# Stacked transformer layers with expert feed-forward, attention and top-two routing

A Trainium2 kernel in raw Bass, and a series of changes to it. Each change is traced through the code, then its result is given.

The kernel runs a chain of layers over eight token groups of 512 tokens: dense expert feed-forwards, two kinds of attention, and a mixture of experts with top-two routing, with normalisations between them. Each layer is written as one program per engine: PE does matmuls and transposes into eight PSUM banks, while ACT and the DVE evacuate and activate, and together with Pool split values into fp16 high and low parts and normalise. Loops go over groups and inside them over experts, pairs or sixteen attention steps, and work on the previous group or coming units is woven into fixed steps named by `closing` and `att`. Buffers such as `P32`, `PH`, `PL`, `HH` and the PSUM banks are reused in small rings. Counted semaphores and each engine's own instruction order keep writers and readers apart.

## The inputs

The reference program's inputs, by name, type and shape:

~~~text
L0_attn_x: float32 [2, 2048, 128]
L0_attn_w_qkv: float32 [128, 384]
L0_attn_b_qkv: float32 [384]
L0_attn_w_o: float32 [128, 128]
L0_attn_b_o: float32 [128]
L0_ffn_Wg: float32 [8, 128, 512]
L0_ffn_Wu: float32 [8, 128, 512]
L0_ffn_Wd: float32 [8, 512, 128]
L1_attn_Wq: float32 [128, 512]
L1_attn_Wkv: float32 [128, 128]
L1_attn_Wo: float32 [512, 128]
L1_attn_norm_w: float32 [128]
L1_attn_norm_b: float32 [128]
L1_attn_out_norm_w: float32 [128]
L1_attn_out_norm_b: float32 [128]
L1_ffn_router_weight: float32 [128, 16]
L1_ffn_gate_up_proj: float32 [16, 128, 128]
L1_ffn_gate_up_proj_bias: float32 [16, 128]
L1_ffn_down_proj: float32 [16, 64, 128]
L1_ffn_down_proj_bias: float32 [16, 128]
~~~

## The kernel

This version passes the check below. Parts that the changes do not touch are left out, as marked.

~~~python
from contextlib import ExitStack
import concourse.bass as bass
from concourse import mybir
F32, F16, U32 = mybir.dt.float32, mybir.dt.float16, mybir.dt.uint32
ALU, ACT, AX = mybir.AluOpType, mybir.ActivationFunctionType, mybir.AxisListType
P = 128
BATCH, SEQ, C = 2, 2048, 128
STRIDE = 4
GT = SEQ // STRIDE
NG = BATCH * STRIDE
TG = GT // P
NT = NG * TG
EPS = 1e-5
E0, F0 = 8, 512
FCH = F0 // P
FSTEPS = E0 * FCH
E1, I1 = 16, 64
PAIRS = E1 // 2
LIMIT = 7.0
H0, D0 = 16, 8
HPU = 4
H1, D1 = 8, 64
USTEPS = 16
MSC = 64.0
ds = bass.ds
def program(nc, d):
    ctx = ExitStack()
    with ctx:
        def sb(name, shape, dt=F32, at=None):
            return (at or ctx).enter_context(nc.sbuf_tensor(name, shape, dt))
        def sem(name):
            return ctx.enter_context(nc.semaphore(name))
        def sems(tag, names):
            return {n: sem(f"{tag}_{n}") for n in names.split()}
        X = sb("X", [P, NT, C])
        XTH = [sb(f"XTH{i}", [P, NT * P], F16) for i in range(2)]
        XTL = [sb(f"XTL{i}", [P, NT * P], F16) for i in range(2)]
        WG = [sb(f"WG{i}", [P, E0, F0], F16) for i in range(2)]
        WU = [sb(f"WU{i}", [P, E0, F0], F16) for i in range(2)]
        WD = [sb(f"WD{i}", [P, E0, FCH, C], F16) for i in range(2)]
        MG = [sb(f"MG{i}", [P, PAIRS, 2, I1], F16) for i in range(2)]
        MU = [sb(f"MU{i}", [P, PAIRS, 2, I1], F16) for i in range(2)]
        MD = [sb(f"MD{i}", [P, PAIRS, C], F16) for i in range(2)]
        RT = [sb(f"RT{i}", [P, E1], F16) for i in range(2)]
# ... lines 45 to 52 left out
        BDR = sb("BDR", [P, C])
        BD = [sb(f"BD{i}", [P, C], F16) for i in range(2)]
        BG = sb("BG", [P, PAIRS])
        BU = sb("BU", [P, PAIRS])
# ... lines 57 to 61 left out
        ONW = sb("ONW", [P, C])
        ONB = sb("ONB", [P, C])
        NW = sb("NW", [P, 1])
        NB = sb("NB", [P, 1])
# ... lines 66 to 68 left out
        MASK = sb("MASK", [P, HPU])
        SEL = sb("SEL", [P, PAIRS, 2, I1], F16)
        IOTA = sb("IOTA", [P, E1])
        SPARE = [sb(f"SPARE{i}", [P, 2]) for i in range(2)]
        NHALF = sb("NHALF", [P, TG])
        BST = sb("BST", [P, TG, 6])
        MV = sb("MV", [P, TG, 2])
        VE = sb("VE", [P, TG])
        RS = sb("RS", [P, TG])
        XN = sb("XN", [P, TG, C])
        XA = sb("XA", [P, GT])
        YT = sb("YT", [P, GT])
        PS = ctx.enter_context(nc.psum_tensor("PS", [P, 8, 512], F32))
        early = ExitStack()
        WST = sb("WST", [P, 4, 3, F0], F32, early)
        RGU = sb("RGU", [P, E1, 2 * I1], F32, early)
        RMD = sb("RMD", [P, PAIRS, C], F32, early)
        RRT = sb("RRT", [P, E1], F32, early)
        RQKV = sb("RQKV", [P, 3, H0 // HPU, 32], F32, early)
# ... lines 88 to 92 left out
        SG = sb("SG", [P, 2, GT], F32, steps)
        H32 = sb("H32", [P, 4, GT], F32, steps)
        HH = sb("HH", [P, 4, GT], F16, steps)
        HL = sb("HL", [P, 4, GT], F16, steps)
# ... lines 97 to 99 left out
        GM = sb("GM", [P, 2, GT], F32, moe)
        UM = sb("UM", [P, 2, GT], F32, moe)
        UC = sb("UC", [P, 2, GT], F32, moe)
        AM = sb("AM", [P, 2, GT], F32, moe)
        S2 = sb("S2", [80, NG * GT], F16, moe)
        LG = sb("LG", [P, TG, E1], F32, moe)
        T8 = sb("T8", [P, TG, 8], F32, moe)
        I8 = sb("I8", [P, TG, 8], U32, moe)
        IF = sb("IF", [P, TG, 2], F32, moe)
        DL = sb("DL", [P, TG], F32, moe)
        TH = sb("TH", [P, TG], F32, moe)
        W12 = sb("W12", [P, 2, TG], F32, moe)
        SA = sb("SA", [P, 2, TG, E1], F32, moe)
        SC = sb("SC", [P, TG, E1], F32, moe)
# ... lines 114 to 116 left out
        QA = sb("QA", [P, 4, GT], F16, late)
        QB = sb("QB", [96, 4, GT], F16, late)
        P32 = sb("P32", [P, 4, GT], F32, late)
        PH = sb("PH", [P, 8, GT], F16, late)
        PL = sb("PL", [P, 8, GT], F16, late)
        MX = sb("MX", [P, 2, USTEPS], F32, late)
        MR = sb("MR", [P, TG], F32, late)
        MT = sb("MT", [P, TG, 32], F16, late)
        OS = sb("OS", [P, TG * (2 * D1 + 1)], F32, late)
        RC = sb("RC", [P, 16], F32, late)
        OT = sb("OT", [P, 256], F32, late)
        AO = sb("AO", [P, TG, H1 * D1], F32, late)
        AOH = sb("AOH", [P, GT], F16, late)
        AOL = sb("AOL", [P, GT], F16, late)
        ON = sb("ON", [P, TG, C], F32, late)
        only0, only1 = ExitStack(), ExitStack()
        KM = sb("KM", [P, 4, HPU, GT], F16, only0)
        KR = sb("KR", [P, GT], F16, only0)
        V0 = sb("V0", [P, 4, 4, HPU, 2 * D0 + 1], F16, only0)
        VF = sb("VF", [P, 4, 32], F32, only0)
        only0.close()
        KA = sb("KA", [P, SEQ], F16, only1)
        KB = sb("KB", [96, SEQ], F16, only1)
# ... lines 140 to 149 left out
        N_LDW = 8
        N_LDC = 17
        def x_dram(t, g):
            return t[g // STRIDE].rearrange("(i p s) c -> s p i c", p=P, s=STRIDE)[g % STRIDE]
        def nf(p, g):
            return 8 * p + g
        def nf_round(p, g, rnd):
            return 8 * p + g if p < 4 else (32 + 2 * g + rnd if p == 4 else 48 + g)
        def carry_pool():
            nc.gpsimd.tensor_tensor(SPARE[1][:, 0:1], NHALF[:, 0:1], NHALF[:, 0:1], ALU.mult)
        def carry_v():
            nc.vector.tensor_copy(SPARE[0][:, 0:1], SPARE[0][:, 1:2])
        def norm_stats(v, p, g, rnd=0):
            r = nf_round(p, g, rnd)
            for i in range(TG):
                src = XN[:, i:i + 1, :] if rnd else X[:, ds(g * TG + i, 1), :]
                nc.vector.bn_stats(BST[:, i, :], src).then_inc(fin["stats"], 1)
            v.wait_ge(fin["stats"], (r + 1) * TG)
            carry_v()
            for i in range(TG):
                nc.vector.bn_aggr(MV[:, i, :], BST[:, i, :]).then_inc(fin["agg"], 1)
        def norm_rstd(pool, p, g, rnd=0):
            r = nf_round(p, g, rnd)
            pool.wait_ge(fin["agg"], (r + 1) * TG)
            carry_pool()
            nc.gpsimd.tensor_scalar(VE[:, :], MV[:, :, 1], EPS, None, ALU.add).then_inc(fin["var"], 1)
            pool.wait_ge(fin["var"], r + 1)
            nc.gpsimd.tensor_tensor(RS[:, :], VE[:, :], NHALF[:, :], ALU.pow).then_inc(fin["rstd"], 1)
        def norm_apply(v, p, g, rnd=0):
            r = nf_round(p, g, rnd)
            v.wait_ge(fin["rstd"], r + 1)
            if not rnd and not (isinstance(g, int) and nf(p, g) == 0):
                v.wait_ge(fin["xp"], nf(p, g))
            for i in range(TG):
                src = XN[:, i:i + 1, :] if rnd else X[:, ds(g * TG + i, 1), :]
                nc.vector.tensor_scalar(XN[:, i:i + 1, :], src, MV[:, i, 0:1], RS[:, i:i + 1],
                                        ALU.subtract, ALU.mult).then_inc(fin["xn"], 1)
        def norm_xn_wait(v, p, g, rnd=0):
            v.wait_ge(fin["xn"], (nf_round(p, g, rnd) + 1) * TG)
        def norm_transpose(pe, p, g, bank):
            norm_xn_wait(pe, p, g, 1 if p == 4 else 0)
            if not (isinstance(g, int) and nf(p, g) == 0):
                pe.wait_ge(fin["xt"], nf(p, g))
            for i in range(TG):
                last = nc.tensor.transpose(PS[:, bank, i * P:(i + 1) * P], XN[:, i, :], ID32[:, :])
            last.then_inc(fin["xp"], 1)
# ... lines 196 to 205 left out
        def norm_lo(v, p, g, bank):
            v.wait_ge(fin["xthi"], nf(p, g) + 1)
            src = XA[:, :] if p == 4 else PS[:, bank, :]
            nc.vector.tensor_tensor(XTL[p % 2][:, ds(g * GT, GT)], src, XTH[p % 2][:, ds(g * GT, GT)],
                                    ALU.subtract).then_inc(fin["xt"], 1)
        def split3(out, w, x, **kw):
            start, stop = kw.pop("start", True), kw.pop("stop", True)
            nc.tensor.matmul(out, w[0], x[0], start=start, stop=False, **kw)
            nc.tensor.matmul(out, w[0], x[1], start=False, stop=False, **kw)
            return nc.tensor.matmul(out, w[1], x[0], start=False, stop=stop, **kw)
        def xt(p, g):
            return (XTH[p % 2][:, ds(g * GT, GT)], XTL[p % 2][:, ds(g * GT, GT)])
        def xt_tile(p, g, i):
            return (XTH[p % 2][:, ds(g * GT + i * P, P)], XTL[p % 2][:, ds(g * GT + i * P, P)])
        def drained(eng, p):
            eng.wait_ge(fin["xt"], nf(p, NG))
        def closing(kind):
            if kind == "ffn":
                return dict(evac=3, turn=5, add=7, stats=8, rstd=8, apply=10, tr=12, hi=14, lo=15)
            return dict(evac=4, turn=4, add=4, stats=(4, 5), apply=(5, 6), tr=6, hi=6, lo=7)
        Y_BANK, F_BANK, N_BANK, B_BANK = 4, 5, 6, 7
        def groups(eng, body):
            body(0, True, False)
            with eng.Fori(1, NG) as g:
                body(g, False, False)
            body(NG, False, True)
        def turn_y(pe, s, g):
            pe.wait_ge(s["yt"], g + 1)
            for i in range(TG):
                last = nc.tensor.transpose(PS[:, F_BANK, i * P:(i + 1) * P], YT[:, i * P:(i + 1) * P],
                                           ID32[:, :])
            last.then_inc(s["ft"], 1)
        def evac_y(a, s, g, steps_n):
            a.wait_ge(s["down"], steps_n * (g + 1))
            nc.scalar.mul(YT[:, :], PS[:, Y_BANK, :], 0.5).then_inc(s["yt"], 1)
        def add_x(v, s, g, off):
            v.wait_ge(s["ft"], g + off + 1)
            xg = X[:, ds(g * TG, TG), :].rearrange("p t c -> p (t c)")
            nc.vector.tensor_tensor(xg, xg, PS[:, F_BANK, :], ALU.add).then_inc(s["x"], 1)
        FFN_LAG = 3
        def ffn_pe(pe, s, p, off):
            k_of = closing("ffn")
            def body(g, first, tail):
                for k in range(FSTEPS if not tail else k_of["lo"] + 1):
# ... lines 250 to 263 left out
                    if (not first or k >= FFN_LAG) and (not tail or k < FFN_LAG):
                        kd = (k - FFN_LAG) % FSTEPS
                        pe.wait_ge(s["h"], n - FFN_LAG + 1)
                        if kd == 0 and not first:
                            pe.wait_ge(s["yt"], gs)
                        e, f = kd // FCH, kd % FCH
                        split3(PS[:, Y_BANK, :], (WD[0][:, e, f, :], WD[1][:, e, f, :]),
# ... lines 271 to 298 left out
        def ffn_dve(v, s, p, off):
            k_of = closing("ffn")
            def body(g, first, tail):
                for k in range(FSTEPS if not tail else k_of["lo"] + 1):
# ... lines 303 to 318 left out
                    if not first and k == k_of["stats"]:
                        v.wait_ge(s["x"], gs)
                        carry_v()
                        norm_stats(v, p + 1, g - 1)
# ... lines 323 to 327 left out
        def norms_pool(pool, p):
            with pool.Fori(0, NG) as g:
                norm_rstd(pool, p, g)
        MOE_LAG = 4
        def route_logits(pe, s, p, gx, off):
            g = gx + off
            pe.wait_ge(fin["xt"], nf(p, gx) + 1)
            if not (isinstance(g, int) and g == 0):
                pe.wait_ge(s["s2"], g)
            for i in range(TG):
                x = xt_tile(p, gx, i)
                last = split3(PS[:, F_BANK, i * E1:(i + 1) * E1], x, (RT[0][:, :], RT[1][:, :]))
            last.then_inc(s["lg"], 1)
        def route_top(v, s, g):
            v.wait_ge(s["lg"], g + 1)
            nc.vector.tensor_copy(LG[:, :, :], PS[:, F_BANK, 0:TG * E1].rearrange("p (t e) -> p t e", e=E1))\
                .then_inc(s["lgs"], 1)
            v.wait_ge(s["lgs"], g + 1)
            carry_v()
            for i in range(TG):
                nc.vector.max(T8[:, i, :], LG[:, i, :]).then_inc(s["t8"], 1)
        def route_index(v, s, g):
            v.wait_ge(s["t8"], TG * (g + 1))
            if not (isinstance(g, int) and g == 0):
                v.wait_ge(s["th"], g)
                v.wait_ge(s["sa"], g)
            nc.vector.tensor_tensor(DL[:, :], T8[:, :, 0], T8[:, :, 1], ALU.subtract).then_inc(s["dl"], 1)
            for i in range(TG):
                nc.vector.max_index(I8[:, i, :], T8[:, i, :], LG[:, i, :]).then_inc(s["i8"], 1)
            v.wait_ge(s["i8"], TG * (g + 1))
            nc.vector.tensor_copy(IF[:, :, :], I8[:, :, 0:2]).then_inc(s["ifl"], 1)
        def route_tanh(a, s, g):
            a.wait_ge(s["dl"], g + 1)
            if not (isinstance(g, int) and g == 0):
                a.wait_ge(s["w12"], 2 * g)
            nc.scalar.activation(TH[:, :], DL[:, :], ACT.Tanh, scale=0.5).then_inc(s["th"], 1)
        def route_scores(pool, s, g):
# ... lines 365 to 374 left out
                                                   W12[:, r, i:i + 1], ALU.is_equal, ALU.mult)
            last.then_inc(s["sa"], 1)
            pool.wait_ge(s["sa"], g + 1)
            nc.gpsimd.tensor_tensor(SC[:, :, :], SA[:, 0, :, :], SA[:, 1, :, :], ALU.add).then_inc(s["sc"], 1)
            pool.wait_ge(s["sc"], g + 1)
            if not (isinstance(g, int) and g == 0):
                pool.wait_ge(s["st"], g)
            carry_pool()
            nc.gpsimd.tensor_copy(S16[:, :, 0:E1], SC[:, :, :]).then_inc(s["s16h"], 1)
            pool.wait_ge(s["s16h"], g + 1)
            nc.gpsimd.tensor_tensor(S16[:, :, 64:64 + E1], SC[:, :, :], S16[:, :, 0:E1],
                                    ALU.subtract).then_inc(s["s16"], 1)
        def route_turn(pe, s, g):
            pe.wait_ge(s["s16"], g + 1)
            pe.wait_ge(s["lgs"], g + 1)
            bank = PS[0:80, F_BANK, :].bitcast(F16)
            for i in range(TG):
                last = nc.tensor.transpose(bank[:, i * P:(i + 1) * P], S16[:, i, :], ID16[:, :])
            last.then_inc(s["st"], 1)
        def route_keep(a, s, g, off):
            a.wait_ge(s["st"], g + off + 1)
            nc.scalar.copy(S2[:, ds(g * GT, GT)], PS[0:80, F_BANK, :].bitcast(F16)[:, 0:GT]).then_inc(s["s2"], 1)
        def moe_groups(eng, body):
            body(0, True, False)
            with eng.Fori(1, NG - 1) as g:
                body(g, False, False)
            body(NG - 1, False, False)
            body(NG, False, True)
        def ahead(g):
            return not (isinstance(g, int) and g + 1 >= NG)
        def moe_pe(pe, s, p, off):
            k_of = closing("moe")
            route_logits(pe, s, p, 0, off)
            route_turn(pe, s, off)
            def body(g, first, tail):
                for k in range(PAIRS if not tail else PAIRS):
                    gs = g + off
                    n = gs * PAIRS + k
                    if not tail:
                        if k == 0:
# ... lines 415 to 430 left out
                    if (not first or k >= MOE_LAG) and (not tail or k < MOE_LAG):
                        kd, gd = (k - MOE_LAG) % PAIRS, g if k >= MOE_LAG else g - 1
                        if kd == 0:
                            if not first:
                                pe.wait_ge(s["yt"], gs)
                            s2 = S2[:, ds(gd * GT, GT)]
                            for part in BD:
                                nc.tensor.matmul(PS[:, Y_BANK, :], part[0:80, :], s2, start=part is BD[0],
                                                 stop=False)
                        pe.wait_ge(s["h"], n - MOE_LAG + 1)
                        split3(PS[:, Y_BANK, :], (MD[0][:, kd, :], MD[1][:, kd, :]),
                               (HH[:, kd % 4, :], HL[:, kd % 4, :]),
                               start=False, stop=kd == PAIRS - 1).then_inc(s["down"], 1)
                    if not tail and k == 1 and ahead(g):
                        route_logits(pe, s, p, g + 1, off)
                    if not first and k == k_of["turn"]:
                        if not tail and ahead(g):
                            pe.wait_ge(s["lgs"], gs + 2)
                        turn_y(pe, s, gs - 1)
                    if not first and k == k_of["tr"]:
                        if p < 5:
                            norm_transpose(pe, p + 1, g - 1, N_BANK)
                    if not first and not tail and k == 0:
                        route_turn(pe, s, gs)
            moe_groups(pe, body)
        def moe_act(a, s, p, off):
            k_of = closing("moe")
            route_tanh(a, s, off)
            route_keep(a, s, 0, off)
            def body(g, first, tail):
                for k in range(PAIRS):
                    gs = g + off
                    n = gs * PAIRS + k
                    if not first and k == k_of["evac"]:
                        evac_y(a, s, gs - 1, PAIRS)
                    if not tail:
                        a.wait_ge(s["gu"], n + 1)
                        if not (first and k < 2):
                            a.wait_ge(s["uc"], n - 1)
                        nc.scalar.activation(UM[:, k % 2, :], PS[:, 2 + k % 2, :], ACT.Identity,
                                             bias=BU1[:, k:k + 1]).then_inc(s["u"], 1)
                    if (not first or k >= 2) and (not tail or k < 2):
                        a.wait_ge(s["prod"], n - 1)
                        if not (first and k < 6):
                            a.wait_ge(s["down"], n - 5)
                        nc.scalar.copy(HH[:, (k - 2) % 4, :], H32[:, k % 2, :]).then_inc(s["hi"], 1)
                    if not tail:
                        a.wait_ge(s["g"], n + 1)
                        if not (first and k < 2):
                            a.wait_ge(s["a"], n - 1)
                        nc.scalar.activation(SG[:, k % 2, :], GM[:, k % 2, :], ACT.Gelu_apprx_sigmoid)\
                            .then_inc(s["sg"], 1)
                    if not tail and k == 3 and ahead(g):
                        route_tanh(a, s, gs + 1)
                    if not first and k == k_of["hi"] and p < 5:
                        norm_hi(a, p + 1, g - 1, N_BANK)
                    if not first and not tail and k == 0:
                        route_keep(a, s, g, off)
            moe_groups(a, body)
        def moe_pool(pool, s, p, off):
            k_of = closing("moe")
            route_scores(pool, s, off)
            def body(g, first, tail):
                for k in range(PAIRS):
                    gs = g + off
                    n = gs * PAIRS + k
                    if (not first or k >= 2) and (not tail or k < 2):
                        pool.wait_ge(s["hi"], n - 1)
# ... lines 499 to 502 left out
                    for rnd in range(2):
                        if not first and k == k_of["stats"][rnd] and p < 5:
                            norm_rstd(pool, p + 1, g - 1, rnd)
                    if not tail and k == 5 and ahead(g):
                        route_scores(pool, s, gs + 1)
            moe_groups(pool, body)
        def moe_dve(v, s, p, off):
# ... lines 510 to 512 left out
            def body(g, first, tail):
                for k in range(PAIRS):
                    gs = g + off
                    n = gs * PAIRS + k
                    one_back = (not first or k >= 1) and (not tail or k < 1)
                    two_back = (not first or k >= 2) and (not tail or k < 2)
# ... lines 519 to 537 left out
                    if one_back:
                        v.wait_ge(s["sg"], n)
                        v.wait_ge(s["uc"], n)
                        nc.vector.tensor_tensor(AM[:, (k - 1) % 2, :], SG[:, (k - 1) % 2, :],
                                                UC[:, (k - 1) % 2, :],
                                                ALU.mult).then_inc(s["a"], 1)
                    if not tail and k == 2 and ahead(g):
                        route_top(v, s, gs + 1)
                    if not tail and k == 3 and ahead(g):
                        route_index(v, s, gs + 1)
                    if not first and k == k_of["add"]:
                        add_x(v, s, g - 1, off)
                    if not first and k == k_of["stats"][0] and p < 5:
                        v.wait_ge(s["x"], gs)
                        carry_v()
                        norm_stats(v, p + 1, g - 1)
                    if not first and k == k_of["apply"][0] and p < 5:
                        norm_apply(v, p + 1, g - 1)
                        norm_xn_wait(v, p + 1, g - 1)
                        carry_v()
                        norm_stats(v, p + 1, g - 1, 1)
                    if not first and k == k_of["apply"][1] and p < 5:
                        norm_apply(v, p + 1, g - 1, 1)
                    if not first and k == k_of["lo"] and p < 5:
                        norm_lo(v, p + 1, g - 1, N_BANK)
            moe_groups(v, body)
        S_BANK, M_BANK, O_BANK, A_BANK, W_BANK = 0, 2, 4, 6, 7
        MLEAD = 22
        AVLAG = 5
        RP = 8
        def att(kind):
            if kind == 0:
                return dict(
                    kind=0, p=1, upg=H0 // HPU, scale=float(D0) ** -0.5, groups=NG, outer=1,
                    k_pe=0, k_ev=1, q_pe=2, q_ev=3, v_pe=4, v_ev=5, m_nm=11, m_pe=12, m_ev=13,
                    o_ev=5, o_post=7, t_pe=9, t_ev=10, w_pe=11, rounds=1, tail=3,
                    x_w=1, x_s=1, st_w=1, st_s=3, ap_w=1, ap_s=7, tr_w=1, tr_s=9, hi_s=10, lo_s=11)
            return dict(
                kind=1, p=4, upg=H1, scale=float(D1) ** -0.5, groups=NG // BATCH, outer=BATCH,
                q_pe=1, q_ev=2, m_nm=11, m_pe=12, m_ev=13, o_ev=5, o_post=7,
                t_pe=9, t_ev=10, w_pe=11, rounds=H1 // 2, tail=5,
                x_w=4, x_s=0, st_w=4, st_s=6, ap_w=4, ap_s=9, tr_w=4, tr_s=11, hi_s=12, lo_s=13)
        def att_run(eng, q, body, before=None):
            def run(base):
                eng.wait_ge(fin["xt"], nf(q["p"] + 1, base))
                if before:
                    before(base)
                body(base, True, False)
                with eng.Fori(1, q["groups"] - 1) as g:
                    body(base + g, False, False)
                body(base + (q["groups"] - 1), False, True)
            if q["outer"] == 1:
                run(0)
            else:
                with eng.Fori(0, q["outer"]) as b:
                    run(b * q["groups"])
        def units(q, first, last):
            return range(-2 if first else 0, q["upg"] + (q["tail"] if last else 0))
        def live(q, uu, first, last):
            return not (first and uu < 0) and not (last and uu >= q["upg"])
        def on_act(c_):
            return c_ % 4 != 3
        def three_of(base, c_):
            return base * 3 + (3 * (c_ // 4) + min(c_ % 4 + 1, 3))
        def wait_steps(eng, q, sem3, sem1, u4, c_):
            if on_act(c_):
                eng.wait_ge(sem3, three_of(u4, c_))
            else:
                eng.wait_ge(sem1, u4 + (c_ // 4 + 1))
        def positive(q, g, uu, c_, first):
            return not (first and uu * USTEPS + c_ < 0)
        def closing_pos(q, g, uu, first, last):
            if uu < 0:
                return None
            if uu >= q["upg"]:
                return g, uu - q["upg"]
            return None if first else (g - 1, uu)
        def att_pe(pe, s, q):
            def prep_qkv0(g, uu, u, what, first):
                hg = uu % q["upg"]
                gg = g + (uu // q["upg"])
                x = xt(q["p"], gg)
                if what == "k":
# ... lines 621 to 637 left out
            def prep_q1(g, uu, u, first):
                h = uu % q["upg"]
                gg = g + (uu // q["upg"])
                if not (first and uu < 1):
                    pe.wait_ge(s["qlo"], u)
                if not (first and uu < 2):
                    pe.wait_ge(s["mrow"], u - 1)
                split3(PS[:, A_BANK, :], [w[:, h, :, :].rearrange("p r d -> p (r d)") for w in WQ1],
                       xt(q["p"], gg)).then_inc(s["qp"], 1)
            def maxima(g, uu, u, pos, first):
                m16 = u * USTEPS + pos
                if pos == 0:
                    pe.wait_ge(s["qlo"], u + 1)
                    if q["kind"] == 0:
                        pe.wait_ge(s["km"], u * HPU + HPU)
                if not (first and uu * USTEPS + pos < 2):
                    pe.wait_ge(s["mx"], m16 - 1)
                r = uu % 4
# ... lines 656 to 664 left out
            def max_rows(u, made):
                pe.wait_ge(s["nm"], u + 1)
                if made:
                    pe.wait_ge(s["vlo"] if q["kind"] == 0 else s["qlo"], u + 2)
                lo = 96 if q["kind"] == 0 else 64
                for i in range(TG):
                    last = nc.tensor.matmul(PS[lo:lo + 32, A_BANK, i * P:(i + 1) * P], MT[:, i, :], ID16[:, :],
                                            start=True, stop=True)
                last.then_inc(s["mt"], 1)
            def scores(g, uu, u, st, first):
                if st == 0:
                    pe.wait_ge(s["mrow"], u + 1)
                if positive(q, g, uu, st - 2, first):
                    if on_act(st - 2):
                        pe.wait_ge(s["pha"], three_of(u * 4, st - 2))
                    else:
                        pe.wait_ge(s["p32"], u * USTEPS + st - 1)
                r = uu % 4
                bank = PS[:, S_BANK + st % 2, :]
                if q["kind"] == 0:
                    j, kt = st // 4, st % 4
                    nc.tensor.matmul(bank, KM[:, r, j, kt * P:(kt + 1) * P], QA[:, r, :],
                                     start=True, stop=True).then_inc(s["st"], 1)
                else:
                    nc.tensor.matmul(bank, KA[:, st * P:(st + 1) * P], QA[:, r, :], start=True, stop=False)
                    nc.tensor.matmul(bank, KB[:, st * P:(st + 1) * P], QB[:, r, :], start=False,
                                     stop=True).then_inc(s["st"], 1)
            def values(g, uu, u, st, first):
                if on_act(st):
                    pe.wait_ge(s["plp"], three_of(u * 4, st))
                else:
                    pe.wait_ge(s["plv"], u * 4 + st // 4 + 1)
                r = st % RP
                if q["kind"] == 0:
                    j, kt = st // 4, st % 4
                    if st == 0 and not (first and uu < 2):
                        pe.wait_ge(s["oev"], u - 1)
                    w = 2 * D0 + 1
                    v = V0[:, uu % 4, kt, j, :]
                    for i in range(TG):
                        o = (i * HPU + j) * w
                        bank = PS[:, O_BANK + uu % 2, :]
                        nc.tensor.matmul(bank[:, o:o + w], PH[:, r, i * P:(i + 1) * P], v,
                                         start=st == 0 and i == 0, stop=False, skip_group_check=True)
                        last = nc.tensor.matmul(bank[:, o + D0:o + w], PL[:, r, i * P:(i + 1) * P], v[:, D0:w],
                                                start=False, stop=kt == 3, skip_group_check=True)
                else:
                    if st == 0 and not (first and uu < 1):
# ... lines 713 to 715 left out
                    for i in range(TG):
                        bank = PS[:, O_BANK + i // 2, :]
                        o = (i % 2) * w
                        nc.tensor.matmul(bank[:, o:o + w], PH[:, r, i * P:(i + 1) * P], v,
                                         start=st == 0 and i % 2 == 0, stop=False, skip_group_check=True)
                        last = nc.tensor.matmul(bank[:, o + D1:o + w], PL[:, r, i * P:(i + 1) * P], v[:, D1:w],
                                                start=False, stop=st == USTEPS - 1, skip_group_check=True)
                last.then_inc(s["av"], 1)
            def turn_out(gg, rnd, u_next):
                pe.wait_ge(s["post"], (gg + 1) * q["upg"])
                if q["kind"] == 0:
                    pe.wait_ge(s["vlo"], u_next)
# ... lines 728 to 733 left out
            def project_out(gg, rnd):
                pe.wait_ge(s["aolo"], gg * q["rounds"] + rnd + 1)
                if rnd == 0:
                    pe.wait_ge(fin["xt"], nf(q["p"] + 1, gg))
                w = WO0 if q["kind"] == 0 else WO1
                for i in range(TG):
                    a = [t[:, i * P:(i + 1) * P] for t in (AOH, AOL)]
                    m = [t[:, :] if q["kind"] == 0 else t[:, rnd, :] for t in w]
                    last = split3(PS[:, W_BANK, i * C:(i + 1) * C], a, m, start=rnd == 0 and i == 0,
                                  stop=rnd == q["rounds"] - 1, skip_group_check=True)
                last.then_inc(s["wo"], 1)
            def prelude1(base):
# ... lines 746 to 792 left out
        def att_act(a, s, q):
            def body(g, first, last):
                for uu in units(q, first, last):
                    u = g * q["upg"] + uu
                    for st in range(USTEPS):
                        n = uu * USTEPS + st
                        ov = uu - 1
                        if live(q, ov, first, last) and st == q["o_ev"]:
                            uo = g * q["upg"] + ov
                            a.wait_ge(s["av"], uo * USTEPS + USTEPS)
                            if not (first and ov < 1):
                                a.wait_ge(s["post"], uo)
# ... lines 805 to 828 left out
                        if live(q, uu, first, last):
# ... lines 830 to 835 left out
                            if on_act(st):
                                if positive(q, g, uu, st - RP, first):
                                    a.wait_ge(s["av"], m - (RP - 1))
                                nc.scalar.activation(PH[:, st % RP, :], PS[:, S_BANK + st % 2, :], ACT.Exp,
                                                     scale=q["scale"]).then_inc(s["pha"], 1)
                        pos = closing_pos(q, g, uu, first, last)
                        if pos:
                            gg, w = pos
                            if st == q["t_ev"] and w < q["rounds"]:
                                a.wait_ge(s["aot"], gg * q["rounds"] + w + 1)
                                if w:
                                    a.wait_ge(s["wo"], gg * q["rounds"] + w)
                                nc.scalar.copy(AOH[:, :], PS[:, A_BANK, :]).then_inc(s["aohi"], 1)
                            if w == q["tr_w"] and st == q["hi_s"]:
                                norm_hi(a, q["p"] + 1, gg, W_BANK)
            def prelude1(base):
                for i4 in range(q["groups"]):
                    gg = base + i4
                    a.wait_ge(s["kp"], gg + 1)
                    nc.scalar.copy(KA[:, ds(i4 * GT, GT)], PS[:, A_BANK, :]).then_inc(s["khi"], 1)
                    a.wait_ge(s["vp"], gg + 1)
                    nc.scalar.copy(V1[:, ds(i4 * TG, TG), D1:2 * D1],
                                   PS[:, W_BANK, 0:TG * D1].rearrange("p (t d) -> p t d", d=D1))\
                        .then_inc(s["vhi"], 1)
            att_run(a, q, body, prelude1 if q["kind"] == 1 else None)
        def att_pool(pool, s, q):
            def body(g, first, last):
                for uu in units(q, first, last):
                    u = g * q["upg"] + uu
                    for st in range(USTEPS):
                        if live(q, uu, first, last) and on_act(st):
                            pool.wait_ge(s["pha"], three_of(u * 4, st))
                            if positive(q, g, uu, st - RP, first):
                                pool.wait_ge(s["av"], u * USTEPS + (st - RP + 1))
                            nc.gpsimd.tensor_tensor(PL[:, st % RP, :], P32[:, st % 4, :], PH[:, st % RP, :],
                                                    ALU.subtract).then_inc(s["plp"], 1)
                        pos = closing_pos(q, g, uu, first, last)
                        if pos:
                            gg, w = pos
                            if q["kind"] == 1 and w == q["x_w"] and st == q["x_s"]:
                                pool.wait_ge(s["oagg"], (gg + 1) * TG)
                                carry_pool()
                                nc.gpsimd.tensor_scalar(VE[:, :], MV[:, :, 1], EPS, None, ALU.add)\
                                    .then_inc(s["ovar"], 1)
                                pool.wait_ge(s["ovar"], gg + 1)
                                nc.gpsimd.tensor_tensor(RS[:, :], VE[:, :], NHALF[:, :], ALU.pow)\
                                    .then_inc(s["orstd"], 1)
                            if w == q["st_w"] and st == q["st_s"]:
                                norm_rstd(pool, q["p"] + 1, gg)
            att_run(pool, q, body)
        def att_dve(v, s, q):
            def body(g, first, last):
                for uu in units(q, first, last):
                    u = g * q["upg"] + uu
                    for st in range(USTEPS):
                        n = uu * USTEPS + st
                        m = u * USTEPS + st
                        if live(q, uu, first, last) and not on_act(st):
                            v.wait_ge(s["p32"], m + 1)
                            if positive(q, g, uu, st - RP, first):
                                v.wait_ge(s["av"], m - (RP - 1))
                            nc.vector.tensor_copy(PH[:, st % RP, :], P32[:, st % 4, :]).then_inc(s["phv"], 1)
                        mu, mpos = (n + MLEAD - 1) // USTEPS, (n + MLEAD - 1) % USTEPS
                        if live(q, mu, first, last):
                            mi = (g * q["upg"] + mu) * USTEPS + mpos
                            v.wait_ge(s["sm"], mi + 1)
                            nc.vector.reduce_max(MX[:, mu % 2, mpos:mpos + 1], PS[:, M_BANK + mpos % 2, :],
                                                 AX.X).then_inc(s["mx"], 1)
                        if live(q, uu, first, last) and not on_act(st):
                            v.wait_ge(s["phv"], u * 4 + st // 4 + 1)
                            nc.vector.tensor_tensor(PL[:, st % RP, :], P32[:, st % 4, :], PH[:, st % RP, :],
                                                    ALU.subtract).then_inc(s["plv"], 1)
                        u1 = u + 1
                        if live(q, uu + 1, first, last) and st == q["m_nm"]:
                            v.wait_ge(s["mx"], u1 * USTEPS + USTEPS)
                            mx = MX[:, (uu + 1) % 2, :].rearrange("p (a b) -> p a b", b=4)
                            if not (first and uu + 1 < 1):
                                v.wait_ge(s["mt"], u1)
                            if q["kind"] == 0:
                                nc.vector.tensor_scalar(MT[:, :, 0:HPU].rearrange("p i j -> p j i"), mx,
                                                        -1.0 / MSC, None, ALU.mult).then_inc(s["nm"], 1)
                            else:
                                nc.vector.reduce_max(MR[:, :], mx, AX.X).then_inc(s["mr"], 1)
                                v.wait_ge(s["mr"], u1 + 1)
                                nc.vector.tensor_scalar(MT[:, :, 0], MR[:, :], -1.0 / MSC, None,
                                                        ALU.mult).then_inc(s["nm"], 1)
                        if live(q, uu + 1, first, last) and st == q["m_ev"]:
                            v.wait_ge(s["mt"], u1 + 1)
                            r = (uu + 1) % 4
# ... lines 925 to 928 left out
                        u2 = u + 2
                        if live(q, uu + 2, first, last):
                            r = (uu + 2) % 4
                            hg = (uu + 2) % q["upg"]
                            if q["kind"] == 0 and st == q["k_ev"]:
                                v.wait_ge(s["khi"], u2 + 1)
# ... lines 935 to 937 left out
                            if q["kind"] == 0 and st == q["k_ev"] + 1:
                                v.wait_ge(s["klo"], u2 + 1)
                                for j in range(HPU):
                                    nc.vector.tensor_scalar(KM[:, r, j, :], KR[:, :], MASK[:, j:j + 1], None,
                                                            ALU.mult).then_inc(s["km"], 1)
                            if q["kind"] == 0 and st == q["q_ev"]:
                                v.wait_ge(s["qhi"], u2 + 1)
                                nc.vector.scalar_tensor_tensor(
# ... lines 946 to 953 left out
                            if q["kind"] == 0 and st == q["v_ev"] + 1:
# ... lines 955 to 958 left out
                                nc.vector.tensor_tensor(V0[:, r, :, :, 0:D0], vf, V0[:, r, :, :, D0:2 * D0],
                                                        ALU.subtract).then_inc(s["vlo"], 1)
                            if q["kind"] == 1 and st == q["q_ev"]:
                                v.wait_ge(s["qhi"], u2 + 1)
                                nc.vector.tensor_copy(QB[0:64, r, :], QA[0:64, r, :])
                                nc.vector.tensor_tensor(QA[64:P, r, :], PS[64:P, A_BANK, :], QA[64:P, r, :],
                                                        ALU.subtract).then_inc(s["qlo"], 1)
                        if live(q, uu - 1, first, last) and st in (q["o_post"], q["o_post"] + 1):
# ... lines 967 to 977 left out
                            else:
                                v.wait_ge(s["rc"], uo + 1)
                                v.wait_ge(s["ot"], uo + 1)
                                if not first and uu >= 1 and (h == 0 if q["kind"] == 0 else h % 2 == 0):
                                    v.wait_ge(s["aot"], (g - 1) * q["rounds"] + (1 if q["kind"] == 0 else 1 + h // 2))
                                rc = RC[:, 0:TG * nh].rearrange("p (t o) -> p t o", o=1)\
                                    .broadcast_to([P, TG * nh, dd])
# ... lines 985 to 994 left out
                        if pos:
# ... lines 996 to 998 left out
                            def wide(t):
                                return t[:, :].rearrange("p (o c) -> p o c", o=1).broadcast_to([P, TG, C])
                            if st == q["t_ev"] and w < q["rounds"]:
                                v.wait_ge(s["aohi"], gg * q["rounds"] + w + 1)
                                nc.vector.tensor_tensor(AOL[:, :], PS[:, A_BANK, :], AOH[:, :],
                                                        ALU.subtract).then_inc(s["aolo"], 1)
                            if w == q["x_w"] and st == q["x_s"]:
                                v.wait_ge(s["wo"], (gg + 1) * q["rounds"])
                                carry_v()
                                if q["kind"] == 0:
# ... lines 1009 to 1084 left out
            def expert(e):
                w = WST[:, e % 4, :, :]
                sp.dma_start(w[:, 0, :], d["L0_ffn_Wg"][e]).then_inc(ld_e[e], 16)
                sp.dma_start(w[:, 1, :], d["L0_ffn_Wu"][e]).then_inc(ld_e[e], 16)
                sp.dma_start(w[:, 2, :].rearrange("p (f c) -> p f c", c=C),
                             d["L0_ffn_Wd"][e].rearrange("(f p) c -> p f c", p=P)).then_inc(ld_e[e], 16)
# ... lines 1091 to 1256 left out
_OUT = (BATCH, SEQ, C)
def kernel(**inputs):
# ... lines 1259 to 1263 left out
    for name, a in inputs.items():
        a = np.ascontiguousarray(a)
        arrays[f"in_{name}"] = a
        aps[name] = nc.dram_tensor(f"in_{name}", a.shape, mybir.dt.from_np(a.dtype), kind="ExternalInput").ap()
    aps["out"] = nc.dram_tensor("out_0", _OUT, F32, kind="ExternalOutput").ap()
# ... lines 1269 to 1272 left out
~~~

## The check

Each version is built for the chip and then run in the instruction-level simulator with its race detector on. The run must end, and the outputs must be finite and agree with the reference within bounds. A version can fail by a data race (a PSUM bank conflict among them), a semaphore race, a deadlock, NaN or inf, wrong values, a read of memory that it has not written, or a refusal by the build. The simulator fills memory that was never written with NaN and refuses most reads of bytes that still belong to an earlier tile.

## Change 1, to the kernel above

~~~diff
--- before.py
+++ after.py
@@ -387,6 +387,8 @@
         def route_turn(pe, s, g):
             pe.wait_ge(s["s16"], g + 1)
             pe.wait_ge(s["lgs"], g + 1)
+            if not (isinstance(g, int) and g < 2):
+                pe.wait_ge(s["x"], g - 1)
             bank = PS[0:80, F_BANK, :].bitcast(F16)
             for i in range(TG):
                 last = nc.tensor.transpose(bank[:, i * P:(i + 1) * P], S16[:, i, :], ID16[:, :])
@@ -450,8 +452,8 @@
                     if not first and k == k_of["tr"]:
                         if p < 5:
                             norm_transpose(pe, p + 1, g - 1, N_BANK)
-                    if not first and not tail and k == 0:
-                        route_turn(pe, s, gs)
+                    if not tail and k == 7 and ahead(g):
+                        route_turn(pe, s, gs + 1)
             moe_groups(pe, body)
         def moe_act(a, s, p, off):
             k_of = closing("moe")
@@ -564,6 +566,7 @@
         S_BANK, M_BANK, O_BANK, A_BANK, W_BANK = 0, 2, 4, 6, 7
         MLEAD = 22
         AVLAG = 5
+        SPLIT_LAG = 2
         RP = 8
         def att(kind):
             if kind == 0:
@@ -889,21 +892,23 @@
                     u = g * q["upg"] + uu
                     for st in range(USTEPS):
                         n = uu * USTEPS + st
-                        m = u * USTEPS + st
-                        if live(q, uu, first, last) and not on_act(st):
+                        cu, ct = (n - SPLIT_LAG) // USTEPS, (n - SPLIT_LAG) % USTEPS
+                        split_here = live(q, cu, first, last) and not on_act(ct)
+                        if split_here:
+                            m = (g * q["upg"] + cu) * USTEPS + ct
                             v.wait_ge(s["p32"], m + 1)
-                            if positive(q, g, uu, st - RP, first):
+                            if positive(q, g, cu, ct - RP, first):
                                 v.wait_ge(s["av"], m - (RP - 1))
-                            nc.vector.tensor_copy(PH[:, st % RP, :], P32[:, st % 4, :]).then_inc(s["phv"], 1)
+                            nc.vector.tensor_copy(PH[:, ct % RP, :], P32[:, ct % 4, :]).then_inc(s["phv"], 1)
                         mu, mpos = (n + MLEAD - 1) // USTEPS, (n + MLEAD - 1) % USTEPS
                         if live(q, mu, first, last):
                             mi = (g * q["upg"] + mu) * USTEPS + mpos
                             v.wait_ge(s["sm"], mi + 1)
                             nc.vector.reduce_max(MX[:, mu % 2, mpos:mpos + 1], PS[:, M_BANK + mpos % 2, :],
                                                  AX.X).then_inc(s["mx"], 1)
-                        if live(q, uu, first, last) and not on_act(st):
-                            v.wait_ge(s["phv"], u * 4 + st // 4 + 1)
-                            nc.vector.tensor_tensor(PL[:, st % RP, :], P32[:, st % 4, :], PH[:, st % RP, :],
+                        if split_here:
+                            v.wait_ge(s["phv"], (g * q["upg"] + cu) * 4 + ct // 4 + 1)
+                            nc.vector.tensor_tensor(PL[:, ct % RP, :], P32[:, ct % 4, :], PH[:, ct % RP, :],
                                                     ALU.subtract).then_inc(s["plv"], 1)
                         u1 = u + 1
                         if live(q, uu + 1, first, last) and st == q["m_nm"]:
~~~

The change issues `route_turn` for the next group at `k == 7` with an added wait on `x`, and runs the DVE's `PH`/`PL` split two steps later. Two things are to be checked: whether `F_BANK` has no pending reader at each `route_turn` and keeps its result until `route_keep`, and whether the delayed split covers every step while its `P32` slot is still intact.

In body `g` PE writes `F_BANK` with the logits of `gs + 1` at `k == 1`, `turn_y` at `k == 4` and the scores of `gs + 1` at `k == 7`. `turn_y` waits `lgs` >= `gs + 2`, so `route_top` has copied the logits. `route_turn` waits `x` >= `gs`, so `add_x` has read the `turn_y` result; body 0 has no `turn_y`. `s16` >= `gs + 2` comes from Pool at `k == 5`, which needs `st` from the previous `route_turn` and, through `hi` and `down`, PE work of `k == 3`. The scores then stay: the next `route_logits` waits `s2` >= `gs + 2`, raised by `route_keep`. Body 7 has no `route_logits`, and its `turn_y` waits for `yt`, which ACT raises at `k == 4` behind `route_keep` at `k == 0`.

Splits fall at `st` 5, 9, 13, and at `st` 1 of the next unit for `ct` 15. In a later body `cu` -1 is live; in the last body the tail serves the final unit. That makes four per unit, the count in `u * 4 + st // 4 + 1`.

`P32` slot 3 is next due for step `ct + 4`, while the split stands in DVE step `ct + 2`. Copy and subtraction share `ct`, and `plv` still rises only after the slot is read, so a wait on it keeps its meaning.

Verdict: it passes the check.

Result: the version passed the check.

## Change 2, to the kernel above

~~~diff
--- before.py
+++ after.py
@@ -574,9 +574,9 @@
                     x_w=1, x_s=1, st_w=1, st_s=3, ap_w=1, ap_s=7, tr_w=1, tr_s=9, hi_s=10, lo_s=11)
             return dict(
                 kind=1, p=4, upg=H1, scale=float(D1) ** -0.5, groups=NG // BATCH, outer=BATCH,
-                q_pe=1, q_ev=2, m_nm=11, m_pe=12, m_ev=13, o_ev=5, o_post=7,
-                t_pe=9, t_ev=10, w_pe=11, rounds=H1 // 2, tail=5,
-                x_w=4, x_s=0, st_w=4, st_s=6, ap_w=4, ap_s=9, tr_w=4, tr_s=11, hi_s=12, lo_s=13)
+                q_pe=1, q_ev=2, m_nm=11, m_pe=12, m_ev=13, o_ev=3, o_post=5,
+                t_pe=5, t_ev=6, w_pe=8, rounds=H1 // 2, tail=5,
+                x_w=3, x_s=10, st_w=4, st_s=3, ap_w=4, ap_s=7, tr_w=4, tr_s=9, hi_s=10, lo_s=11)
         def att_run(eng, q, body, before=None):
             def run(base):
                 eng.wait_ge(fin["xt"], nf(q["p"] + 1, base))
@@ -694,7 +694,7 @@
                     pe.wait_ge(s["plp"], three_of(u * 4, st))
                 else:
                     pe.wait_ge(s["plv"], u * 4 + st // 4 + 1)
-                r = st % RP
+                r = st % 4
                 if q["kind"] == 0:
                     j, kt = st // 4, st % 4
                     if st == 0 and not (first and uu < 2):
~~~

The change moves the kind-1 output evacuation, transposes, projections and closing norm to earlier steps, and makes `values` index its `PH` and `PL` slots by `st % 4`. Two things are to be checked: whether `turn_out` at step 5 can get its `post` count without PE work queued behind it, and whether `values` reads the slots that the writers filled for the same `st`.

In kind 1 the DVE's block for unit `uu - 1` runs at steps 5 and 6, and the `AOL` subtraction at `t_ev` 6. Within step 6 the `o_post` block is printed ahead of `if pos:`, so the DVE works off `post` for unit 7 before it waits for `aohi`. The count of 8 in `turn_out` does not hang on a DVE instruction behind that wait.

ACT writes `PH[:, st % RP, :]` and Pool `PL[:, st % RP, :]`, with `RP = 8`. `values` serves both kinds and now reads `r = st % 4`. Take kind 0, which runs at `p=1`, unit 0, step 4. The wait is `plp` >= `three_of(0, 4)`, which is 4; the data lies in slot 4, but slot 0 is read, filled for step 0.

ACT refills slot 0 at step 8, and the `av` wait there asks for 8 - 7 = 1. The first `values` satisfies that, while the step-4 `values` raises `av` to 5. `plp` 4 vouches for step 4, not for the `Exp` of step 8. Neither side waits for the other, so write and read of `PH` race; without overlap the product would still pair the wrong step with `V0`.

Verdict: it fails with a data race.

Result: the version failed with a data race.

~~~text
RaceCondition: Single-core race (core 0)
READ(PH) without proper synchronization with prior op WRITE(PH) which is Activation instruction #600, but this READ is only synchronized with Activation instructions through #598.
Prior Instruction I-4226 : ACT Activation wait:S[att0_av]>=1 out=[dt.float16@PH_set:[[4096, 128], [1, 512]]] in=[dt.float32@PS_set:[[4096, 128], [1, 512]], 0, 0.3535533905932738, 0] func=ActivationFunctionType.Exp  update:S[att0_pha]++1
Current Instruction I-18393 :  PE Matmult wait:S[att0_plp]>=4 out=[dt.float32@PS_set+2065:[[4096, 128], [1, 17]]] in=[dt.float16@V0_set+17:[[1088, 128], [1, 17]], dt.float16@PH_set:[[4096, 128], [1, 128]]] start_tensor_calc=False stop_tensor_calc=False tile_size=(128, 128) tile_position=(0, 0) 
~~~

## Change 3, on top of change 1

~~~diff
--- before.py
+++ after.py
@@ -387,8 +387,6 @@
         def route_turn(pe, s, g):
             pe.wait_ge(s["s16"], g + 1)
             pe.wait_ge(s["lgs"], g + 1)
-            if not (isinstance(g, int) and g < 2):
-                pe.wait_ge(s["x"], g - 1)
             bank = PS[0:80, F_BANK, :].bitcast(F16)
             for i in range(TG):
                 last = nc.tensor.transpose(bank[:, i * P:(i + 1) * P], S16[:, i, :], ID16[:, :])
@@ -452,8 +450,8 @@
                     if not first and k == k_of["tr"]:
                         if p < 5:
                             norm_transpose(pe, p + 1, g - 1, N_BANK)
-                    if not tail and k == 7 and ahead(g):
-                        route_turn(pe, s, gs + 1)
+                    if not first and not tail and k == 0:
+                        route_turn(pe, s, gs)
             moe_groups(pe, body)
         def moe_act(a, s, p, off):
             k_of = closing("moe")
~~~

The change returns `route_turn` to `k == 0` of its own group and removes its wait on `x`, keeping the two-step delay of the DVE split. Two things are to be checked: whether `add_x` has finished reading `F_BANK` before `route_turn` writes it, by the remaining waits, and whether the delayed split still produces every `plv` before `values` and the reuse of `P32` depend on it.

On `F_BANK`, `route_turn(pe, s, gs)` at `k == 0` follows the `turn_y` that body `g - 1` issues at `k == 4`; `add_x` reads it at DVE `k == 4`. Where `p < 5`, PE passes `norm_transpose` at `k == 6` of that body. It waits for `fin["xn"]`, which the DVE raises in `norm_apply`, behind `v.wait_ge(s["x"], gs)`. Where `p` is 5, PE's `pe.wait_ge(s["h"], n - MOE_LAG + 1)` at `k == 0` asks for pair 4 of body `g - 1`. Its `HH` is copied after `prod`, and that pair's `AM` is DVE work at `k == 5`, behind `add_x`. Body 0 has no `turn_y`. The bank is free each time.

The split for `ct` 3, 7, 11, 15 stands two steps later, so a unit's last one is at `st` 1 of the next unit. A later body reaches it with `cu` -1, the last body through its tail of 3 or 5 units. `values` for step 15 asks for `plv` of `u * 4 + 4`, exactly these four.

The split's copy opens DVE step `ct + 2`, ahead of that step's other waits; its subtraction follows in the same step, behind the `sm` wait and `reduce_max` where there is one. `P32` slot 3 is needed again for step `ct + 4`, and `AVLAG = 5`; both lie later.

Verdict: it passes the check.

Result: the version passed the check.

## Change 4, on top of change 3

~~~diff
--- before.py
+++ after.py
@@ -904,9 +904,9 @@
                             v.wait_ge(s["sm"], mi + 1)
                             nc.vector.reduce_max(MX[:, mu % 2, mpos:mpos + 1], PS[:, M_BANK + mpos % 2, :],
                                                  AX.X).then_inc(s["mx"], 1)
-                        if split_here:
-                            v.wait_ge(s["phv"], (g * q["upg"] + cu) * 4 + ct // 4 + 1)
-                            nc.vector.tensor_tensor(PL[:, ct % RP, :], P32[:, ct % 4, :], PH[:, ct % RP, :],
+                        if live(q, uu, first, last) and not on_act(st):
+                            v.wait_ge(s["phv"], u * 4 + st // 4 + 1)
+                            nc.vector.tensor_tensor(PL[:, st % RP, :], P32[:, st % 4, :], PH[:, st % RP, :],
                                                     ALU.subtract).then_inc(s["plv"], 1)
                         u1 = u + 1
                         if live(q, uu + 1, first, last) and st == q["m_nm"]:
~~~

The change issues the DVE's `PL` subtraction at step `st` again, while the copy into `PH` stays `SPLIT_LAG` steps behind. Two things are to be checked: whether `P32` and `PH` slots `st % 4` and `st % RP` hold the same step's data when subtracted, and whether the `phv` count the subtraction waits for comes from copies earlier in the DVE's program order.

The subtraction reads `P32[:, st % 4, :]` and `PH[:, st % RP, :]`; for step 3 of unit 0 both are slot 3. The copy that serves this step has `ct` 3, takes `P32[:, ct % 4, :]` and fills `PH[:, ct % RP, :]`, the same slots. The wait `v.wait_ge(s["phv"], u * 4 + st // 4 + 1)` gives 0 + 0 + 1 = 1, the number of that very copy. So the indices agree, and the data would match once the count is met.

`phv` is raised by the `tensor_copy` under `split_here`, a DVE instruction. With `SPLIT_LAG = 2`, `ct` 3 is reached at `n` 5, while the subtraction for step 3 stands at `n` 3. Before that, `ct` 15 came up at `n` 1 with `cu` -1, which `live` rejects in the first body, so `phv` is still 0.

The Trainium skill's page "PSUM — Partial Sum Buffer" states that the VectorE queue is strict FIFO, so the copy at `n` 5 cannot pass the waiting subtraction at `n` 3. The DVE waits for its own later instruction. Its remaining work, including `plv` that `values` awaits, never issues, and the other engines stop: deadlock.

Verdict: it deadlocks.

Result: the version deadlocked.

~~~text
DeadlockException: Deadlock detected!
simulate(): machine quiescent with 55 timeline(s) still parked — deadlock:
  core 0 I-11302: parked on SemWait { wait: SyncWait { sync_type: semaphore, id: 185, ant_name: Some("att0_phv"), wait_mode: sem_ge_imm, wait_value: Some(1), wait_reg: None }, receive_overhead_ns: 7 }
  core 0 I-11304: parked on DeviceAcquire { device: Engine { engine: DVE, component: WAIT_STAGE }, role: OTHER, parts: DeviceParts { mask: 65535, mode: 0 } }
  core 0 I-11306: parked on DeviceAcquire { device: Engine { engine: DVE, component: WAIT_STAGE }, role: OTHER, parts: DeviceParts { mask: 65535, mode: 0 } }
  core 0 I-11308: parked on DeviceAcquire { device: Engine { engine: DVE, component: WAIT_STAGE }, role: OTHER, parts: DeviceParts { mask: 65535, mode: 0 } }
[cut]
~~~

## Change 5, on top of change 3

~~~diff
--- before.py
+++ after.py
@@ -575,9 +575,9 @@
                     x_w=1, x_s=1, st_w=1, st_s=3, ap_w=1, ap_s=7, tr_w=1, tr_s=9, hi_s=10, lo_s=11)
             return dict(
                 kind=1, p=4, upg=H1, scale=float(D1) ** -0.5, groups=NG // BATCH, outer=BATCH,
-                q_pe=1, q_ev=2, m_nm=11, m_pe=12, m_ev=13, o_ev=5, o_post=7,
-                t_pe=9, t_ev=10, w_pe=11, rounds=H1 // 2, tail=5,
-                x_w=4, x_s=0, st_w=4, st_s=6, ap_w=4, ap_s=9, tr_w=4, tr_s=11, hi_s=12, lo_s=13)
+                q_pe=1, q_ev=2, m_nm=11, m_pe=12, m_ev=13, o_ev=3, o_post=5,
+                t_pe=5, t_ev=6, w_pe=8, rounds=H1 // 2, tail=5,
+                x_w=3, x_s=10, st_w=4, st_s=3, ap_w=4, ap_s=7, tr_w=4, tr_s=9, hi_s=10, lo_s=11)
         def att_run(eng, q, body, before=None):
             def run(base):
                 eng.wait_ge(fin["xt"], nf(q["p"] + 1, base))
@@ -695,7 +695,7 @@
                     pe.wait_ge(s["plp"], three_of(u * 4, st))
                 else:
                     pe.wait_ge(s["plv"], u * 4 + st // 4 + 1)
-                r = st % RP
+                r = st % 4
                 if q["kind"] == 0:
                     j, kt = st // 4, st % 4
                     if st == 0 and not (first and uu < 2):
~~~

The change moves the kind-1 output evacuation, transposes, projections and closing norm to earlier steps, and has `values` pick its `PH` and `PL` slots by `st % 4`. Two things are to be checked: whether the slot `values` reads is the one written for that `st`, and whether the DVE, with its split delayed, can raise `post` without PE work queued behind `turn_out`.

The `PH` ring has `RP = 8` slots: ACT writes `PH[:, st % RP, :]` and Pool subtracts into `PL[:, st % RP, :]`. `values` now takes `r = st % 4` for both attention kinds. In kind 0, unit 0, step 4 was written to slot 4, yet `values` reads slot 0 after `plp` >= `three_of(0, 4)`, count 4. Slot 0 holds step 0.

ACT's ring guard is `a.wait_ge(s["av"], m - (RP - 1))`. For step 8, which refills slot 0, that is `av` >= 1, raised by `values` of step 0. The step-4 read ends with `av` at 5, and this guard does not hold the `Exp` of step 8 until then. The write to `PH` slot 0 is therefore unordered with the read still under way: a data race. The number would be wrong even without overlap.

For `post`, the DVE block at steps 5 and 6 is printed before `if pos:` in step 6, so it precedes the `aohi` wait. The delayed split gives `plv` for `ct` 15 at step 1 of the next unit, ahead of `o_ev` 3. That place opens no ring, and kind 1 at `p=4` comes after the kind-0 race anyway.

Verdict: it fails with a data race.

Result: the version failed with a data race.

~~~text
RaceCondition: Single-core race (core 0)
WRITE(PH) without proper synchronization with prior op READ(PH) which is PE instruction #2533, but this WRITE is only synchronized with PE instructions through #2522.
Prior Instruction I-18425 :  PE Matmult wait:S[att0_plp]>=4 out=[dt.float32@PS_set+2065:[[4096, 128], [1, 17]]] in=[dt.float16@V0_set+17:[[1088, 128], [1, 17]], dt.float16@PH_set:[[4096, 128], [1, 128]]] start_tensor_calc=False stop_tensor_calc=False tile_size=(128, 128) tile_position=(0, 0) 
Current Instruction I-4226 : ACT Activation wait:S[att0_av]>=1 out=[dt.float16@PH_set:[[4096, 128], [1, 512]]] in=[dt.float32@PS_set:[[4096, 128], [1, 512]], 0, 0.3535533905932738, 0] func=ActivationFunctionType.Exp  update:S[att0_pha]++1
~~~

## Change 6, to the kernel above

~~~diff
--- before.py
+++ after.py
@@ -570,7 +570,7 @@
                 return dict(
                     kind=0, p=1, upg=H0 // HPU, scale=float(D0) ** -0.5, groups=NG, outer=1,
                     k_pe=0, k_ev=1, q_pe=2, q_ev=3, v_pe=4, v_ev=5, m_nm=11, m_pe=12, m_ev=13,
-                    o_ev=5, o_post=7, t_pe=9, t_ev=10, w_pe=11, rounds=1, tail=3,
+                    o_ev=5, o_post=7, t_pe=8, t_ev=9, w_pe=11, rounds=1, tail=3,
                     x_w=1, x_s=1, st_w=1, st_s=3, ap_w=1, ap_s=7, tr_w=1, tr_s=9, hi_s=10, lo_s=11)
             return dict(
                 kind=1, p=4, upg=H1, scale=float(D1) ** -0.5, groups=NG // BATCH, outer=BATCH,
~~~

The change moves the kind-0 output transpose from step 9 to step 8 and its evacuation from step 10 to step 9, leaving the other steps alone. Two things are to be checked: whether the DVE can raise the `post` count for `turn_out` without PE work queued behind that wait, and whether `A_BANK` is free of the `vlo` preparation's reads when the transpose writes it.

In kind 0 `upg` is 4, and `turn_out` for `gg` waits `post` >= `(gg + 1) * 4`. `closing_pos` puts it in unit `uu` 0 of the next group, now at step 8. The last of those four units is `uu - 1`, which the DVE handles at steps 7 and 8. `AOL`, the DVE's wait on the transpose, comes at `t_ev` 9, behind it. ACT evacuates that unit at `o_ev` 5 and asks for `AOH` work only at 9. The DVE's split at step 7 needs scores of step 7, one step ahead of `turn_out`. So neither ACT nor the DVE reaches a need for the transposes before `post` is complete.

The V preparation ends on the DVE with `vlo` at `v_ev + 1`, step 6. `turn_out` waits `pe.wait_ge(s["vlo"], u_next)`. Besides, `post` comes from steps 7 and 8 of the same DVE queue, which the Trainium skill's page "PSUM — Partial Sum Buffer" calls strict FIFO, so those reads are done. After the transposes, `AOL` reads `A_BANK` at step 9 behind `aohi`. `max_rows` rewrites it only after `nm`, DVE work of step 11.

Verdict: it passes the check.

Result: the version passed the check.

## Change 7, to the kernel above

~~~diff
--- before.py
+++ after.py
@@ -387,6 +387,8 @@
         def route_turn(pe, s, g):
             pe.wait_ge(s["s16"], g + 1)
             pe.wait_ge(s["lgs"], g + 1)
+            if not (isinstance(g, int) and g < 2):
+                pe.wait_ge(s["x"], g - 1)
             bank = PS[0:80, F_BANK, :].bitcast(F16)
             for i in range(TG):
                 last = nc.tensor.transpose(bank[:, i * P:(i + 1) * P], S16[:, i, :], ID16[:, :])
@@ -450,8 +452,8 @@
                     if not first and k == k_of["tr"]:
                         if p < 5:
                             norm_transpose(pe, p + 1, g - 1, N_BANK)
-                    if not first and not tail and k == 0:
-                        route_turn(pe, s, gs)
+                    if not tail and k == 7 and ahead(g):
+                        route_turn(pe, s, gs + 1)
             moe_groups(pe, body)
         def moe_act(a, s, p, off):
             k_of = closing("moe")
~~~

The change issues `route_turn` for the next group at `k == 7` of the current one, with an added wait on `x`, instead of at `k == 0` of its own group. Two things are to be checked: whether `s16` and `x` can reach their awaited counts without later PE work, and whether the transposed scores in `F_BANK` survive until `route_keep` has copied them to `S2`.

At `k == 7` of body `g`, `route_turn` for `gs + 1` waits `s16` >= `gs + 2`, `lgs` >= `gs + 2` and `x` >= `gs`. Pool makes `s16` in `route_scores` at `k == 5`, which asks for `st` >= `gs + 1`, the previous `route_turn`. Ahead of it, Pool needs `hi` >= `n - 1`; ACT's copy at `k == 5` needs `down` >= `n - 5`, which is `8 * gs`. PE reaches that at `k == 3`, with `kd` 7. `x` comes from `add_x` at DVE `k == 4`, after `ft` of the `turn_y` at PE `k == 4`. All of it lies ahead of `k == 7`. Body 0 has no `turn_y`, and there the `x` wait is skipped if `off` is 0.

After the transposes, the next `F_BANK` writer is `route_logits` at `k == 1` of body `g + 1`. It waits `s2` >= `gs + 2`, and `route_keep` of group `gs + 1` raises that count. Body 7 has no `route_logits`; its `turn_y` waits for `yt` from `evac_y` at ACT `k == 4`. `route_keep` stands at ACT `k == 0`, and the Trainium skill's page "PSUM — Partial Sum Buffer" calls the ScalarE queue strict FIFO. So `S2` has the scores before either rewrite.

Verdict: it passes the check.

Result: the version passed the check.
